# A change to a kernel

A Trainium2 kernel in raw Bass. Each change is traced through the code before it is run; then its result is given, and at the end why.

## The inputs

From the reference program:

~~~python
kernel_name = 'mk_adj_preln_d2_adj_r2_fd6dc4'
~~~

The reference program's inputs, by name, type and shape:

~~~text
x: float32 [8, 1024, 256]
adj: int32 [8, 1024, 1024]
L0_gnn_attn_w: float32 [3, 512]
L0_gnn_attn_b: float32 [3]
L0_gnn_W1: float32 [3, 256, 1024]
L0_gnn_b1: float32 [3, 1024]
L0_gnn_W2: float32 [3, 1024, 256]
L0_gnn_b2: float32 [3, 256]
L0_gnn_g1: float32 [3, 256]
L0_gnn_beta1: float32 [3, 256]
L0_gnn_g2: float32 [3, 256]
L0_gnn_beta2: float32 [3, 256]
L1_gnn_W: float32 [256, 256]
L1_gnn_a: float32 [512, 1]
~~~

## The kernel

This version passes the check below. Parts that the changes do not touch are left out, as marked.

~~~python
import math
from contextlib import ExitStack
import concourse.bass as bass
from concourse import mybir
P = 128
BATCH, N, D = 8, 1024, 256
LAYERS, FF = 3, 1024
NT = N // P
KD = D // P
FT = FF // P
HALF = N // 2
HT = NT // 2
# ... lines 13 to 15 left out
W_SCALE = 64.0
NF = 2 * FT
LAG = 2
GRING = 3
ORDER = [(0, 0), (1, 0), (0, 1), (1, 1), (0, 2), (2, 0), (0, 3), (1, 2), (2, 1), (3, 0), (1, 3), (2, 2),
         (3, 1), (4, 0), (2, 3), (3, 2), (4, 1), (5, 0), (3, 3), (4, 2), (5, 1), (6, 0), (4, 3), (5, 2),
         (7, 0), (6, 1), (5, 3), (7, 1), (6, 2), (7, 2), (6, 3), (7, 3)]
STEPS = len(ORDER)
STEP_OF = {gl: k for k, gl in enumerate(ORDER)}
# ... lines 25 to 27 left out
VERY_LATE = {1, 6, 24, 30, 31}
AHEAD = {11, 15, 19, 23, 27}
END = 24
def is_gat(k):
    return ORDER[k][1] == LAYERS
def ffn_index(k):
    return sum(not is_gat(i) for i in range(k))
def bank_uses(k):
# ... lines 36 to 60 stand in the diff
    if q >= STEPS:
        return dict(col=None, ct=None, s1=None, sj=None, row={}, units={}, shift={})
    v = variant(q)
    if v == "ahead":
# ... lines 65 to 79 stand in the diff
    x_v = x.rearrange("b (t p) d -> b p t d", p=P)
    out_v = out.rearrange("b (t p) d -> b p t d", p=P)
    adj_v = adj.rearrange("b (t p) n -> b p t n", p=P)
    w_scratch = nc.dram_tensor("w_scratch", (LAYERS, P, 4 * 2048), f16).ap()
    ctx = ExitStack()
    with ctx:
# ... lines 86 to 93 left out
        nms = sb("nms", [P, NT, N], bf16)
# ... lines 95 to 104 left out
        gb2 = sb("gb2", [P, 2, D])
# ... lines 106 to 114 left out
        identb = sb("identb", [P, P], bf16)
# ... lines 116 to 121 left out
        s1 = sb("s1", [P, NT])
# ... lines 123 to 156 left out
        RB = ps("RB", [P, N])
        TH = ps("TH", [P, KD, 2 * P])
        TP = ps("TP", [P, KD, 2 * P])
# ... lines 160 to 165 stand in the diff
        w0_ready = sem("w0_ready")
        w0_hi = sem("w0_hi")
        w0_lo = sem("w0_lo")
# ... lines 169 to 175 left out
        gb2_ready = sem("gb2_ready")
# ... lines 177 to 183 left out
        agg_done = sem("agg_done")
# ... lines 185 to 222 left out
        x_done = sem("x_done")
# ... lines 224 to 235 left out
        aff_done = [sem(f"aff_done{i}") for i in range(2)]
# ... lines 237 to 240 left out
        LN1, LN2, LNR, LNG = range(4)
# ... lines 242 to 254 left out
        def fi(k):
            return ffn_index(k)
# ... lines 257 to 260 left out
        GAT_STEP = {g: STEP_OF[(g, 3)] for g in range(BATCH)}
        block = ctx.enter_context(nc.Block())
        @block.sync
        def _(sp):
            def load_x(g):
                if g > 0:
                    sp.wait_ge(nm_done, 8 * (g - 1) + 1)
                for h in range(2):
                    sp.dma_start(xx[:, g % 3, HT * h:HT * (h + 1), 0:D],
                                 x_v[g][:, HT * h:HT * (h + 1), :]).then_inc(x0_ready, 16)
# ... lines 271 to 276 left out
            def load_gb(gb, g, beta, l, s):
                sp.dma_start(gb[:, 0, :], g[l].partition_broadcast(P)).then_inc(s, 16)
                sp.dma_start(gb[:, 1, :], beta[l].partition_broadcast(P)).then_inc(s, 16)
# ... lines 280 to 297 left out
            def start():
# ... lines 299 to 314 left out
                sp.dma_start(st1[0:LAYERS * FT, 1920:2048], b1.rearrange("l (f p) -> (l f) p", p=P))\
                    .then_inc(raw_ready, 16)
                sp.dma_start(st1[:, 0:LAYERS * D], b2.rearrange("l d -> (l d)").partition_broadcast(P))\
                    .then_inc(raw_ready, 16)
                sp.dma_start(hTf[:, 0:1024].bitcast(f32).rearrange("p (k d) -> p k d", k=KD),
                             gatW.rearrange("(k p) d -> p k d", p=P)).then_inc(raw_ready, 16)
                load_gb(gb1, g1, beta1, 0, gb1_ready)
# ... lines 322 to 330 stand in the diff
                        sp.wait_ge(nm_done, 8 * (max(r for a, r in RAW_AT.items() if a < k) + 1))
                        if gg > 0:
                            sp.wait_ge(out_done, 128 * gg)
                    else:
                        sp.wait_ge(nms_done, 8 * (GAT_STEP[5] + 1))
                        sp.wait_ge(x1_done, 8 * gg)
                    if gg > 0:
                        sp.wait_ge(dg_step, 9 * gg)
                    sp.dma_start(dgi[:, :], adj[gg].rearrange("i j -> (i j)")[0:N * N:N + 1]
# ... lines 340 to 345 stand in the diff
                        sp.wait_ge(agg_done, 8 * GAT_STEP[r - 3] + 8)
                        sp.wait_ge(out_done, 128 * (r - 2))
                    load_x(r)
# ... lines 349 to 363 left out
                else:
                    later = [i for i in range(k + 1, STEPS) if not is_gat(i)]
                    if later:
                        ln = layer(later[0])
                        sp.wait_ge(aff_done[0], 8 * fi(k) + 8)
                        load_gb(gb1, g1, beta1, ln, gb1_ready)
                        if layer(k) != ln:
# ... lines 371 to 373 left out
                            sp.wait_ge(f2_done, HT * fi(k) + HT)
# ... lines 375 to 381 left out
        def _(pool):
# ... lines 383 to 389 left out
            def constants():
# ... lines 391 to 405 left out
                pool.tensor_copy(identb[:, :], ident[:, :]).then_inc(const_ready, 1)
                pool.wait_ge(const_ready, 19)
            def ln_rstd(kind, i, j):
# ... lines 409 to 421 left out
            def affine(kind, k, t):
                gb, s = ((gb1, gb1_ready), (gb2, gb2_ready))[kind]
                v = xc[:, k % 2, t, :]
                o = (v, xx[:, slot(k), t, 0:D])[kind]
                n = 8 * fi(k) + t + 1
                if t == 0:
                    pool.wait_ge(s, 32 * (fi(k) + 1))
                pool.wait_ge(norm_done[kind], n)
                pool.tensor_tensor(out=v, in0=v, in1=gb[:, 0, :], op=ALU.mult).then_inc(mul_done[kind], 1)
                pool.wait_ge(mul_done[kind], n)
                pool.tensor_tensor(out=o, in0=v, in1=gb[:, 1, :], op=ALU.add).then_inc(aff_done[kind], 1)
# ... lines 433 to 441 left out
            def x1_add(g, t):
                if t == 0:
                    pool.wait_ge(x1_ready, 16 * (g + 1))
                pool.wait_ge(aff_done[1], 8 * fi(STEP_OF[(g, 2)]) + t + 1)
# ... lines 446 to 456 left out
            def ffn_step(k):
                i = fi(k)
                raw, gat = RAW_AT.get(k), GAT_AT.get(k)
                def x1_pair(j):
                    if gat is not None:
                        x1_add(gat, 2 * j)
                        x1_add(gat, 2 * j + 1)
                if k > 0 and not is_gat(k - 1):
                    tail(k - 1)
                if k + 1 in VERY_LATE and raw is not None:
                    for j in range(NT // 2):
                        ln_rstd(LNR, raw, j)
                        if j >= 1:
                            ln_rstd(LN1, i, j - 1)
                            affine(LN1, k, 2 * j - 2)
# ... lines 472 to 511 stand in the diff
                        if n in (3, 5, 7, 9):
                            self_edges(raw, n - 3)
                            self_edges(raw, n - 2)
                    if gat is not None and early and n in (1, 3, 5, 7):
                        ln_rstd(LNG, gat, n // 2)
                    if n == 11:
                        ln_rstd(LN2, i, 0)
# ... lines 519 to 538 left out
            def link(n, ins):
                ins.then_inc(b2_step, 1)
# ... lines 541 to 576 left out
        def _(act):
            def normalise(kind, k, t):
                i = fi(k) if kind in (LN1, LN2) else k
                act.wait_ge(nb_done[kind], 4 * i + t // 2 + 1)
                if kind in (LN1, LN2):
                    src = dst = xc[:, k % 2, t, :]
                elif kind == LNR:
                    src = dst = xx[:, k % 3, t, 0:D]
                else:
                    src, dst = x1_of(k)[:, t, :], xg[:, t % 2, :]
                    if t >= 2:
                        act.wait_ge(pt_done, 4 * k + t // 2)
                act.activation(dst, src, ACT.Relu if kind in (LNR, LNG) else ACT.Identity,
                               bias=nb[:, kind, t:t + 1], scale=rs[:, kind, t:t + 1])\
                   .then_inc(norm_done[kind], 1)
            def normalise_pair(kind, k, j):
                normalise(kind, k, 2 * j)
                normalise(kind, k, 2 * j + 1)
            def ht_high(k, j):
                act.wait_ge(ht_done, 4 * fi(k) + j + 1)
                if j == 0 and k == 0:
                    act.wait_ge(gw_step, 3)
                if j == 0 and k > 0 and is_gat(k - 1):
                    act.wait_ge(o_ready, 8 * (ORDER[k - 1][0] + 1))
                act.activation(hT[:, 0, :, 2 * P * j:2 * P * (j + 1)], TH[:, :, :], ACT.Copy)\
                   .then_inc(hth_done, 1)
# ... lines 603 to 619 left out
            def exps(q, u):
                h, jt = divmod(u, NT)
                act.wait_ge(x_done, 16 * q + u + 1)
                v = pw[:, jt, h * HALF:(h + 1) * HALF]
# ... lines 624 to 629 stand in the diff
                                   scale=-(1.0 - SLOPE)).then_inc(r2_done, 1)
                else:
                    act.activation(r2s[:, :], RB[:, :], ACT.Copy, scale=-(1.0 - SLOPE)).then_inc(r2_done, 1)
            def shifted_mask(q, it):
                act.wait_ge(cc_done, 2 * q + it // HT + 1)
                act.activation(nms[:, it, :], nm[:, slot(q), it, :], ACT.Identity, bias=cc[:, it:it + 1])\
                   .then_inc(nms_done, 1)
            def gat_pair(g, j):
                act.wait_ge(pt_done, 4 * g + j + 1)
                act.activation(xgT[:, 0, :, :], TP[:, :, :], ACT.Copy).then_inc(pth_done, 1)
            def gat_values(g, j):
                act.wait_ge(wh_done, 4 * g + j + 1)
                act.activation(xx[:, g % 3, 2 * j:2 * j + 2, 0:D], THf[:, :].rearrange("p (a d) -> p a d", a=2),
                               ACT.Copy, scale=1.0 / W_SCALE).then_inc(wv_done, 1)
# ... lines 644 to 652 left out
                act.activation(nm2[:, 4096:6144].bitcast(f16), nm2[:, 0:4096].bitcast(f32), ACT.Copy,
                               scale=W_SCALE).then_inc(piece_hi, 1)
# ... lines 655 to 675 stand in the diff
                raw, gat = RAW_AT.get(k), GAT_AT.get(k)
                early = k + 1 not in VERY_LATE
                opening(k)
                for t in range(NT):
                    if raw is not None and k + 1 in VERY_LATE and t % 2 == 1:
                        normalise_pair(LNR, raw, t // 2)
                    if t in (2, 4, 6):
# ... lines 683 to 715 stand in the diff
                        piece_high(2 * k + n // 9)
                    if tabs["s1"] == 8 + n:
                        r2_copy(k + 1)
                    shifts(k, 8 + n)
                    if raw is not None and early and n in (2, 4, 6, 8):
                        normalise_pair(LNR, raw, n // 2 - 1)
                    if k + 2 in AHEAD and n == 12:
# ... lines 723 to 734 left out
                    if n == 15:
                        normalise_pair(LN2, k, 1)
                closing(k)
            def gat_step(k):
                g = ORDER[k][0]
                tabs = prep_tables(k)
                gat = GAT_AT.get(k)
# ... lines 742 to 750 stand in the diff
                            normalise_pair(LNG, gat, 0)
                        if t == 6:
                            gat_pair(gat, 0)
                            normalise_pair(LNG, gat, 1)
                        if t == 7:
                            gat_values(gat, 0)
                            gat_pair(gat, 1)
# ... lines 758 to 783 left out
        def _(dve):
# ... lines 785 to 793 left out
            def residual1(k, t):
                i = fi(k)
                dve.wait_ge(agg_done, 8 * k + t + 1)
# ... lines 797 to 799 left out
                if t == 0 and k >= 2:
                    dve.wait_ge(aff_done[1], 8 * (i - 1) if is_gat(k - 1) else 8 * max(i - 1, 0))
# ... lines 802 to 806 left out
            def residual2(k, t):
                i = fi(k)
                dve.wait_ge(f2_done, HT * i + t // 2 + 1)
                dve.wait_ge(aff_done[0], 8 * i + t + 1)
                v = xc[:, k % 2, t, :]
                o = OB[(t % HT) // 2][:, (t % 2) * D:(t % 2 + 1) * D]
                ins = dve.scalar_tensor_tensor(out=v, in0=o, scalar=1.0 / W_SCALE, in1=v, op0=ALU.mult,
                                               op1=ALU.add)
                if t % 2 == 1:
                    ins.then_inc(ob_free, 1)
# ... lines 817 to 819 left out
            def scores(q, t):
# ... lines 821 to 826 left out
                else:
                    dve.wait_ge(aff_done[1], 8 * fi(STEP_OF[(g, l - 1)]) + t + 1)
# ... lines 829 to 841 left out
            def col(ins):
                col_count[0] += 1
                ins.then_inc(col_step, 1)
                return col_count[0]
            def columns(q):
                v = sc[:, q % 4, :, :]
                dve.wait_ge(si_done, scores_made[0])
                dve.wait_ge(sc_done, scores_made[0])
                n = col(dve.tensor_copy(c3[:, :, 0, :], v))
                dve.wait_ge(col_step, n)
                n = col(dve.tensor_tensor(out=cr[:, :, :], in0=v, in1=c3[:, :, 0, :], op=ALU.subtract))
                dve.wait_ge(col_step, n)
                n = col(dve.tensor_copy(c3[:, :, 1, :], cr[:, :, :]))
                dve.wait_ge(col_step, n)
                dve.tensor_tensor(out=c3[:, :, 2, :], in0=cr[:, :, :], in1=c3[:, :, 1, :],
                                  op=ALU.subtract).then_inc(c3_done, 1)
            def cT_copy(q):
                dve.wait_ge(ct_done, q + 1)
                dve.tensor_copy(cT[:, :], TPb[0:64, 0:P]).then_inc(cT_done, 1)
            def constants(q):
                l = layer(q)
                dve.tensor_scalar(sj8[:, q % 2, :], sc[:, q % 4, 0, :], 1.0 - SLOPE, None, ALU.mult)
                dve.tensor_scalar(sj2[:, q % 2, :], sc[:, q % 4, 0, :], SLOPE, None, ALU.mult)
                if l < LAYERS:
                    ins = dve.tensor_scalar(s1[:, :], sc[:, q % 4, 1, :], ab[:, l:l + 1], None, ALU.add)
                else:
                    ins = dve.tensor_copy(s1[:, :], sc[:, q % 4, 1, :])
                dve.wait_ge(col_step, col(ins))
# ... lines 870 to 885 left out
            def shift_columns(q, h):
                c = slice(HT * h, HT * (h + 1))
                dve.wait_ge(max_done, 8 * q + HT * (h + 1))
                if layer(q) == LAYERS:
                    dve.tensor_scalar(ef[:, ORDER[q][0] % 2, c], M[:, c], NOEDGE / 2, None, ALU.is_lt)
                n = col(dve.tensor_tensor(out=um[:, 0, c], in0=s1[:, c], in1=M[:, c], op=ALU.add))
                dve.wait_ge(col_step, n)
                n = col(dve.scalar_tensor_tensor(out=um[:, 1, c], in0=um[:, 0, c], scalar=SLOPE,
                                                 in1=um[:, 0, c], op0=ALU.mult, op1=ALU.max))
                dve.wait_ge(col_step, n)
                dve.tensor_tensor(out=cc[:, c], in0=s1[:, c], in1=um[:, 1, c], op=ALU.subtract)\
                   .then_inc(cc_done, 1)
# ... lines 898 to 907 stand in the diff
                cols = slice(2 * P * j, 2 * P * (j + 1))
                dve.tensor_tensor(out=hT[:, 1, :, cols], in0=TH[:, :, :], in1=hT[:, 0, :, cols],
                                  op=ALU.subtract).then_inc(htl_done, 1)
            def g_low(k, n):
                i = NF * fi(k) + n
# ... lines 913 to 928 left out
            def gat_statistics(g, j):
                dve.wait_ge(x1_done, 8 * g + 2 * j + 2)
                statistics(LNG, g, (2 * j, 2 * j + 1), x1_of(g))
            def gat_edges(g):
                dve.wait_ge(dg_ready, 16 * (g + 1))
                dve.tensor_scalar(dgm[:, :], dgi[:, :], 0.0, NOEDGE, ALU.is_equal, ALU.mult)\
                   .then_inc(dg_step, 1)
                dve.wait_ge(dg_step, 9 * g + 1)
                for t in range(NT):
                    d = nm[:, g % 3, t, t * P:(t + 1) * P]
                    dve.scalar_tensor_tensor(out=d, in0=ident[:, :], scalar=dgm[:, t:t + 1], in1=d,
                                             op0=ALU.mult, op1=ALU.add).then_inc(dg_step, 1)
            def gat_low(g, j):
                dve.wait_ge(pth_done, 4 * g + j + 1)
                dve.tensor_tensor(out=xgT[:, 1, :, :], in0=TP[:, :, :], in1=xgT[:, 0, :, :],
                                  op=ALU.subtract).then_inc(ptl_done, 1)
            def gat_sum(g):
                dve.wait_ge(cs_done, g + 1)
                dve.tensor_copy(csum[:, :], TPf[:, 0:D]).then_inc(csc_done, 1)
            def elu_a(k, t):
                g = ORDER[k][0]
                n = 8 * g + t + 1
                dve.wait_ge(agg_done, 8 * k + t + 1)
# ... lines 952 to 980 left out
            def mask_rows(q, tiles):
                for t in tiles:
                    row_max(q, t)
                    if t % HT == HT - 1:
                        shift_columns(q, t // HT)
            def tile_scores(k, at):
                if k == 0 or is_gat(k - 1) or next_of(k - 1) is None:
                    return
                if k + 1 in LATE:
                    tiles = {2: (4, 5), 3: (6, 7)}.get(at, ())
                else:
# ... lines 992 to 1001 stand in the diff
                if tabs["col"] == at:
                    columns(k + 1)
                if tabs["ct"] == at:
                    cT_copy(k + 1)
                    constants(k + 1)
                mask_rows(k + 1, tabs["row"].get(at, ()))
            def early_columns(k):
                if k + 2 < STEPS and variant(k + 2) == "early":
                    columns(k + 2)
            def finish(k):
                tabs = prep_tables(k)
# ... lines 1013 to 1019 left out
                mask_rows(q, tabs["row"].get(END, ()))
                for u in tabs["units"].get(END, ()):
                    score(q, u)
            def unit_scores(k, at):
                for u in prep_tables(k)["units"].get(at - 1, ()):
                    score(k + 1, u)
            def ffn_step(k):
# ... lines 1027 to 1061 stand in the diff
                    if n == 8:
                        residual2(k, 0)
                        residual2(k, 1)
                    if n == 9:
# ... lines 1066 to 1068 left out
                    prepare(k, 8 + n)
# ... lines 1070 to 1080 left out
                    if raw is not None:
                        if not early:
# ... lines 1083 to 1085 left out
                            if n == 3:
                                columns(k + 1)
                        else:
                            if n in (0, 2, 4, 6):
                                raw_statistics(raw, n // 2)
                            if n in (1, 3, 5, 7):
                                edges(raw, n - 1)
# ... lines 1093 to 1137 stand in the diff
                        if t == 3:
                            gat_edges(gat)
                        if t >= 4:
                            gat_statistics(gat, t - 4)
                        if t >= 6:
                            gat_low(gat, t - 6)
# ... lines 1144 to 1166 left out
            dve.wait_ge(aw_ready, 16 * (LAYERS + 2))
# ... lines 1168 to 1181 left out
            for k in range(STEPS):
                if is_gat(k):
                    gat_step(k)
                else:
                    ffn_step(k)
        @block.tensor
        def _(pe):
# ... lines 1189 to 1208 stand in the diff
                    pe.wait_ge(*th_after[-1])
                for i in range(2):
                    for d in range(KD):
                        ins = pe.transpose(TH[:, d, i * P:(i + 1) * P],
                                           xc[:, k % 2, 2 * j + i, d * P:(d + 1) * P], ident[:, :])
                ins.then_inc(ht_done, 1)
                th_after.append((htl_done, 4 * fi(k) + j + 1))
            def hidden(k, n):
# ... lines 1217 to 1223 left out
                if f == 0:
                    pe.wait_ge(htl_done, 4 * fi(k) + 2 * h + 2)
# ... lines 1226 to 1232 left out
                for kd in range(KD):
# ... lines 1234 to 1237 left out
                    ins = mm(o[:, :], wl, hT[:, 0, kd, cols], False, kd == KD - 1)
                ins.then_inc(f1_done, 1)
            def second(k, n):
                h, f = divmod(n, FT)
                i = NF * fi(k) + n
                for b in range(2):
# ... lines 1244 to 1251 left out
                    for c in range(2):
# ... lines 1253 to 1258 left out
                        ins = mm(o, gl, w2h, False, f == FT - 1 and c == 1)
                    if f == FT - 1:
                        ins.then_inc(f2_done, 1)
                if f < FT - 1:
                    ins.then_inc(s2_done, 1)
            def transpose_c(q):
                pe.wait_ge(c3_done, q + 1)
                if tp_after:
                    pe.wait_ge(*tp_after[-1])
                pe.transpose(TPb[0:64, 0:P], c3[:, :, :, :].rearrange("p v a t -> p (v a t)"),
                             identb[:, :]).then_inc(ct_done, 1)
                tp_after.append((cT_done, q + 1))
            def spread(v, done):
                for t in range(NT):
                    ins = mm(RB[:, t * P:(t + 1) * P], sel[32 * v:32 * v + 32, t, :],
                             cT[32 * v:32 * v + 32, :], True, True)
                ins.then_inc(done, 1)
# ... lines 1276 to 1298 stand in the diff
                for i in range(2):
                    for d in range(KD):
                        ins = pe.transpose(TP[:, d, i * P:(i + 1) * P], xg[:, i, d * P:(d + 1) * P],
                                           ident[:, :])
                ins.then_inc(pt_done, 1)
                tp_after.append((ptl_done, 4 * g + j + 1))
            def gat_product(g, j):
                pe.wait_ge(ptl_done, 4 * g + j + 1)
                pe.wait_ge(*th_after[-1])
                for i in range(2):
                    o = THf[:, i * D:(i + 1) * D]
                    rows = slice(i * P, (i + 1) * P)
                    for kd in range(KD):
                        mm(o, xgT[:, 0, kd, rows], gw[:, 0, kd, :], kd == 0, False)
                        mm(o, xgT[:, 0, kd, rows], gw[:, 1, kd, :], False, False)
                        ins = mm(o, xgT[:, 1, kd, rows], gw[:, 0, kd, :], False, kd == KD - 1)
                ins.then_inc(wh_done, 1)
                th_after.append((wv_done, 4 * g + j + 1))
            def gat_colsum(g):
                pe.wait_ge(wv_done, 4 * g + 4)
                pe.wait_ge(*tp_after[-1])
                for jt in range(NT):
                    ins = mm(TPf[:, 0:D], onesf[:, :], xx[:, g % 3, jt, 0:D], jt == 0, jt == NT - 1)
                ins.then_inc(cs_done, 1)
                tp_after.append((csc_done, g + 1))
            def prepare(k, at):
                tabs = prep_tables(k)
                if tabs["ct"] == at:
                    transpose_c(k + 1)
                if tabs["s1"] == at:
                    spread_s1(k + 1)
                if tabs["sj"] == at:
                    spread_sj(k + 1)
                for u in tabs["units"].get(at, ()):
# ... lines 1333 to 1356 stand in the diff
                    if k + 2 in AHEAD:
                        if n == 10:
                            transpose_c(k + 2)
                        if n == 11:
# ... lines 1361 to 1384 stand in the diff
                            gat_product(gat, t - 6)
                        if t >= 5:
                            gat_transpose(gat, t - 5)
                if gat is not None:
                    gat_product(gat, 2)
                    gat_transpose(gat, 3)
# ... lines 1391 to 1403 left out
            pe.transpose(THf[:, 0:LAYERS * FT], st1[0:LAYERS * FT, 1920:2048],
                         ident[0:LAYERS * FT, 0:LAYERS * FT]).then_inc(b1t_done, 1)
# ... lines 1406 to 1415 left out
def kernel(**inputs):
# ... lines 1417 to 1422 left out
    for name in _INS:
        a = _np.ascontiguousarray(inputs[name])
        arrays[f"in_{name}"] = a
        args.append(nc.dram_tensor(f"in_{name}", a.shape, _mybir.dt.from_np(a.dtype),
# ... lines 1427 to 1431 left out
~~~

## The check

Each version is built for the chip and then run in the instruction-level simulator with its race detector on. The run must end, and the outputs must be finite and agree with the reference within bounds. A version can fail by a data race, a semaphore race, a deadlock, NaN or inf, wrong values, a read of memory that it has not written, or a refusal by the build. The simulator fills memory that was never written with NaN and refuses most reads of bytes that still belong to an earlier tile.

## Change 1, to the kernel above

~~~diff
--- before.py
+++ after.py
@@ -36,25 +36,32 @@
     return sum(8 if is_gat(i) else 12 for i in range(k))
 def variant(q):
     return "late" if q in LATE else "very late" if q in VERY_LATE else "ahead" if q in AHEAD else "early"
+CARRY = {k for k in range(1, STEPS) if is_gat(k - 1) or k in VERY_LATE}
+GAT_FFN_LATE = {5, 29}
 MAX_FE = {2: (0,), 3: (1,), 4: (2,), 5: (3,), 6: (4, 5), 7: (6, 7)}
+MAX_FD = {3: (0, 1), 4: (2,), 5: (3, 4), 6: (5,), 7: (6, 7)}
 MAX_FL = {7: (0, 1), 8: (2, 3), 9: (4, 5), 10: (6, 7)}
 MAX_FV = {15: (0, 1), 16: (2, 3), 17: (4, 5), 18: (6, 7)}
-MAX_GE = {2: (0, 1), 3: (2, 3), 4: (4, 5), 5: (6, 7)}
+MAX_FG = {19: (0, 1), 20: (2, 3), 21: (4, 5), 22: (6, 7)}
+MAX_GE = {3: (0,), 4: (1, 2), 5: (3, 4), 6: (5, 6), 7: (7,)}
 MAX_AHEAD = {22: (0, 1), 23: (2, 3), END: (4, 5, 6, 7)}
 ALL8 = tuple(range(NT))
 ALL16 = tuple(range(2 * NT))
+TO12 = tuple(range(12))
 UNITS_FE = {9: (0, 1), **{8 + u: (u,) for u in range(2, 16)}}
 UNITS_FL = {12: (0, 1), 13: (2,), 14: (3,), 15: (4, 5), 16: (6,), 17: (7,), 18: (8, 9), 19: (10,),
             20: (11,), 21: (12, 13), 22: (14,), 23: (15,)}
-UNITS_FV = {19: (0, 1), 20: (2, 3), 21: (4, 5), 22: (6, 7), 23: (8, 9), END: (10, 11, 12, 13, 14, 15)}
+UNITS_FV = {19: (0, 1), 20: (2, 3), 21: (4, 5), 22: (6, 7), 23: (8, 9), END: (10, 11)}
+UNITS_FG = {23: (0, 1), END: (2, 3, 4, 5, 6, 7)}
 UNITS_FC = {9 + i: (2 * i, 2 * i + 1) for i in range(8)}
-UNITS_GE = {6: (0, 1), 7: (2, 3), END: tuple(range(4, 16))}
-UNITS_GA = {4: (0, 1), 5: (2, 3), 6: (4, 5), 7: (6, 7), END: tuple(range(8, 16))}
+UNITS_GE = {END: TO12}
+UNITS_GA = {3: (0, 1), 4: (2, 3), 5: (4, 5), 6: (6, 7), END: (8, 9, 10, 11)}
 SHIFT_FE = {7: (0, 1, 2, 3), 11: (4,), 12: (5,), 13: (6,), 14: (7,)}
 SHIFT_FL = {10: (0, 1), 11: (2, 3), 13: (4,), 14: (5,), 15: (6,), 16: (7,)}
 SHIFT_FV = {18: (0, 1), 19: (2, 3), 20: (4, 5), 21: (6, 7)}
+SHIFT_FG = {21: (0, 1), 22: (2, 3), END: (4, 5, 6, 7)}
 SHIFT_FC = {7: (0, 1, 2, 3), 9: (4, 5), 10: (6, 7)}
-SHIFT_GE = {5: (0, 1, 2, 3), 7: (4, 5, 6, 7)}
+SHIFT_GE = {6: (0, 1), 7: (2, 3), END: (4, 5, 6, 7)}
 SHIFT_GA = {0: (0, 1), 1: (2, 3), 2: (4, 5), 3: (6, 7)}
 def prep_tables(k):
     q = k + 1
@@ -65,15 +72,29 @@
         return dict(col=None, ct=None, s1=None, sj=None, row={}, units=UNITS_GA, shift=SHIFT_GA)
     if v == "early":
         if is_gat(k):
-            return dict(col=None, ct=-1, s1=0, sj=1, row=MAX_GE, units=UNITS_GE, shift=SHIFT_GE)
+            return dict(col=None, ct=0, s1=2, sj=3, row=MAX_GE, units=UNITS_GE, shift=SHIFT_GE)
+        if k in CARRY:
+            return dict(col=None, ct=0, s1=1, sj=3, row=MAX_FD, units=UNITS_FE, shift=SHIFT_FE)
         if q + 1 in AHEAD:
-            return dict(col=None, ct=-1, s1=0, sj=1, row=MAX_FE, units=UNITS_FC, shift=SHIFT_FC)
-        return dict(col=None, ct=-1, s1=0, sj=1, row=MAX_FE, units=UNITS_FE, shift=SHIFT_FE)
+            return dict(col=None, ct=0, s1=1, sj=2, row=MAX_FE, units=UNITS_FC, shift=SHIFT_FC)
+        return dict(col=None, ct=0, s1=1, sj=2, row=MAX_FE, units=UNITS_FE, shift=SHIFT_FE)
     if v == "late":
         return dict(col=3, ct=4, s1=5, sj=6, row=MAX_FL, units=UNITS_FL, shift=SHIFT_FL)
+    if k in GAT_FFN_LATE:
+        return dict(col=15, ct=16, s1=17, sj=18, row=MAX_FG, units=UNITS_FG, shift=SHIFT_FG)
     if not is_gat(k):
         return dict(col=None, ct=12, s1=13, sj=14, row=MAX_FV, units=UNITS_FV, shift=SHIFT_FV)
-    return dict(col=END, ct=END, s1=END, sj=END, row={END: ALL8}, units={END: ALL16}, shift={END: ALL8})
+    return dict(col=END, ct=END, s1=END, sj=END, row={END: ALL8}, units={END: TO12}, shift={END: ALL8})
+def carried(k):
+    if k not in CARRY:
+        return {}
+    if k - 1 in GAT_FFN_LATE:
+        return {0: (8, 9, 10, 11), 1: (12, 13), 2: (14, 15)}
+    return {0: (12, 13), 1: (14, 15)}
+def score_bank(q, u):
+    if q in CARRY and u in (8, 9, 12, 13, 14, 15):
+        return ("TH", "TP")[u % 2]
+    return ("R0", "R1")[u % 2]
 def build(nc, x, adj, attn_w, attn_b, W1, b1, W2, b2, g1, beta1, g2, beta2, gatW, gata, out):
     f32, f16, bf16, i32 = mybir.dt.float32, mybir.dt.float16, mybir.dt.bfloat16, mybir.dt.int32
     ALU, ACT = mybir.AluOpType, mybir.ActivationFunctionType
@@ -160,6 +181,7 @@
         THf = TH[:, :, :].rearrange("p a b -> p (a b)")
         TPf = TP[:, :, :].rearrange("p a b -> p (a b)")
         TPb = TPf.bitcast(bf16)
+        BANK = {"TH": THf, "TP": TPf, "R0": RB[:, 0:HALF], "R1": RB[:, HALF:N]}
         const_ready = sem("const_ready")
         aw_ready = sem("aw_ready")
         raw_ready = sem("raw_ready")
@@ -322,9 +344,6 @@
                 load_gb(gb2, g2, beta2, 0, gb2_ready)
             def step(k):
                 g, l = ORDER[k]
-                if l < LAYERS and k > 0:
-                    sp.wait_ge(aff_done[1], 8 * fi(k))
-                    load_gb(gb2, g2, beta2, l, gb2_ready)
                 if k in GAT_AT:
                     gg = GAT_AT[k]
                     if gg < 6:
@@ -340,6 +359,9 @@
                                  .rearrange("(t p) -> p t", p=P), allow_slow_non_contiguous=True)\
                         .then_inc(dg_ready, 16)
                     sp.dma_start(x1_of(gg), x_v[gg]).then_inc(x1_ready, 16)
+                if l < LAYERS and k > 0:
+                    sp.wait_ge(aff_done[1], 8 * fi(k))
+                    load_gb(gb2, g2, beta2, l, gb2_ready)
                 if k in RAW_AT:
                     r = RAW_AT[k]
                     if r >= 3:
@@ -472,40 +494,29 @@
                             affine(LN1, k, 2 * j - 1)
                         self_edges(raw, 2 * j)
                         self_edges(raw, 2 * j + 1)
-                elif k + 1 in VERY_LATE:
-                    x1_pair(0)
-                    x1_pair(1)
-                    ln_rstd(LN1, i, 0)
-                    affine(LN1, k, 0)
-                    affine(LN1, k, 1)
-                    x1_pair(2)
-                    x1_pair(3)
-                    ln_rstd(LNG, gat, 0)
-                    ln_rstd(LN1, i, 1)
-                    affine(LN1, k, 2)
-                    affine(LN1, k, 3)
-                    ln_rstd(LNG, gat, 1)
-                    ln_rstd(LNG, gat, 2)
-                    ln_rstd(LN1, i, 2)
-                    affine(LN1, k, 4)
-                    affine(LN1, k, 5)
-                    ln_rstd(LNG, gat, 3)
                 else:
                     for j in range(NT // 2 - 1):
                         ln_rstd(LN1, i, j)
                         affine(LN1, k, 2 * j)
                         affine(LN1, k, 2 * j + 1)
                         x1_pair(j)
-                ln_rstd(LN1, i, 3)
                 early = k + 1 not in VERY_LATE
+                if k in GAT_FFN_LATE:
+                    x1_pair(3)
+                    ln_rstd(LNG, gat, 0)
+                    ln_rstd(LNG, gat, 1)
                 for n in range(NF):
                     if n % 2 == 1:
                         g_low(k, n)
                     if n == 1:
+                        ln_rstd(LN1, i, 3)
                         affine(LN1, k, 6)
                         affine(LN1, k, 7)
                         if early:
                             x1_pair(3)
+                        if k in GAT_FFN_LATE:
+                            ln_rstd(LNG, gat, 2)
+                            ln_rstd(LNG, gat, 3)
                     if raw is not None and early:
                         if n in (1, 3, 5, 7):
                             ln_rstd(LNR, raw, n // 2)
@@ -624,6 +635,8 @@
                 act.activation(v, v, ACT.Exp, bias=sj2[:, q % 2, jt:jt + 1]).then_inc(exp_done, 1)
             def r2_copy(q):
                 act.wait_ge(row1_done, q + 1)
+                if q > 0:
+                    act.wait_ge(x_done, 16 * q)
                 l = layer(q)
                 if l < LAYERS:
                     act.activation(r2s[:, :], RB[:, :], ACT.Identity, bias=nab[:, l:l + 1],
@@ -655,21 +668,29 @@
             def opening(k):
                 tabs = prep_tables(k)
                 low = k > 0 and not is_gat(k - 1)
+                first = NT if k in CARRY else NT + 2
                 for u in range(NT, 2 * NT):
+                    if low and u in range(first, first + 4):
+                        normalise(LN2, k - 1, u - first + HT)
                     exps(k, u)
-                    if u == NT + 2 and tabs["s1"] == 0:
+                    if u == NT + 6 and tabs["s1"] == 1 and k not in CARRY:
                         r2_copy(k + 1)
-                    if low and u in (NT + 2, NT + 3, NT + 4, NT + 5):
-                        normalise(LN2, k - 1, u - (NT + 2) + HT)
             def shifts(k, at):
                 for it in prep_tables(k)["shift"].get(at, ()):
                     shifted_mask(k + 1, it)
             def closing(k):
                 if k + 1 < STEPS:
-                    if prep_tables(k)["s1"] == END:
+                    tabs = prep_tables(k)
+                    if tabs["s1"] == END:
                         r2_copy(k + 1)
+                    if k in GAT_FFN_LATE:
+                        for u in range(NT):
+                            exps(k + 1, u)
+                        shifts(k, END)
+                        return
                     shifts(k, END)
-                    for u in range(NT):
+                    done = [u for at, us in tabs["units"].items() if is_gat(k) and at < NT for u in us]
+                    for u in range(len(done), NT):
                         exps(k + 1, u)
             def ffn_step(k):
                 tabs = prep_tables(k)
@@ -683,33 +704,23 @@
                         normalise_pair(LN1, k, t // 2 - 1)
                     if t in (4, 6):
                         ht_high(k, t // 2 - 2)
-                    if tabs["s1"] == t and t > 0:
+                    if tabs["s1"] == t and (t > 1 or k in CARRY):
                         r2_copy(k + 1)
                     shifts(k, t)
-                    if gat is not None and not early:
-                        if t == 5:
-                            normalise_pair(LNG, gat, 0)
-                        if t == 6:
-                            gat_pair(gat, 0)
-                            normalise_pair(LNG, gat, 1)
-                        if t == 7:
-                            gat_values(gat, 0)
-                            gat_pair(gat, 1)
-                            normalise_pair(LNG, gat, 2)
+                    if t == 7 and k in GAT_FFN_LATE:
+                        normalise_pair(LNG, gat, 0)
                 for n in range(NF):
                     gelu(k, n)
-                    if gat is not None and not early:
-                        if n == 0:
-                            gat_values(gat, 1)
-                            gat_pair(gat, 2)
-                            normalise_pair(LNG, gat, 3)
-                        if n == 1:
-                            gat_values(gat, 2)
-                            gat_pair(gat, 3)
-                            gat_values(gat, 3)
                     if n == 1:
+                        ht_high(k, 2)
                         normalise_pair(LN1, k, 3)
-                        ht_high(k, 2)
+                    if k in GAT_FFN_LATE:
+                        if n in (1, 2, 3, 5):
+                            gat_pair(gat, (1, 2, 3, 5).index(n))
+                        if n in (1, 2, 3):
+                            normalise_pair(LNG, gat, n)
+                        if n in (2, 3, 5, 6):
+                            gat_values(gat, (2, 3, 5, 6).index(n))
                     if n == 4:
                         ht_high(k, 3)
                     if k < 2 and n in (3, 9):
@@ -742,9 +753,11 @@
                 opening(k)
                 for t in range(NT):
                     elu(g, t)
-                    if tabs["s1"] == t and t > 0:
+                    if tabs["s1"] == t:
                         r2_copy(k + 1)
                     shifts(k, t)
+                    for u in tabs["units"].get(t - 1, ()):
+                        exps(k + 1, u)
                     if gat is not None:
                         if t == 5:
                             act.wait_ge(max_done, 8 * k + 8)
@@ -898,10 +911,11 @@
             def score(q, u):
                 h, jt = divmod(u, NT)
                 half = slice(h * HALF, (h + 1) * HALF)
+                b = BANK[score_bank(q, u)]
                 dve.wait_ge(mt_done, 16 * q + u + 1)
                 dve.scalar_tensor_tensor(out=pw[:, jt, half], in0=r2s[:, half],
                                          scalar=sj8[:, q % 2, jt:jt + 1],
-                                         in1=RB[:, (u % 2) * HALF:(u % 2 + 1) * HALF],
+                                         in1=b,
                                          op0=ALU.max, op1=ALU.add).then_inc(x_done, 1)
             def ht_low(k, j):
                 dve.wait_ge(hth_done, 4 * fi(k) + j + 1)
@@ -992,10 +1006,6 @@
                     tiles = {2: (4,), 3: (5,), 4: (6,), 5: (7,)}.get(at, ())
                 for t in tiles:
                     scores(next_of(k - 1), t)
-            def before(k):
-                if prep_tables(k)["ct"] == -1:
-                    cT_copy(k + 1)
-                    constants(k + 1)
             def prepare(k, at):
                 tabs = prep_tables(k)
                 tile_scores(k, at)
@@ -1027,35 +1037,45 @@
                 raw, gat = RAW_AT.get(k), GAT_AT.get(k)
                 nxt = next_of(k)
                 early = k + 1 not in VERY_LATE
-                before(k)
                 for t in range(NT):
                     if t == 5:
                         ht_low(k, 0)
                     if t == 7:
                         ht_low(k, 1)
+                        prepare(k, 7)
                     residual1(k, t)
+                    for u in carried(k).get(t, ()):
+                        score(k, u)
                     if raw is not None and not early:
                         if t % 2 == 0:
                             raw_statistics(raw, t // 2)
                         edges(raw, t)
                     if k == 0 and t in (1, 3):
                         w0_low(t // 2)
-                    prepare(k, t)
-                    if gat is not None and not early:
-                        if t == 3:
-                            gat_edges(gat)
-                        if t in (4, 5, 6, 7):
-                            gat_statistics(gat, t - 4)
-                        if t in (6, 7):
-                            gat_low(gat, t - 6)
+                    if t < 7:
+                        prepare(k, t)
+                    if k in GAT_FFN_LATE and t in (5, 6):
+                        gat_statistics(gat, t - 5)
                 for n in range(NF):
                     if n % 2 == 0:
                         g_low(k, n)
-                    if gat is not None and not early and n in (0, 1):
-                        gat_low(gat, 2 + n)
+                    if k in GAT_FFN_LATE:
+                        if n == 0:
+                            gat_statistics(gat, 2)
+                            gat_statistics(gat, 3)
+                        if n == 5:
+                            ht_low(k, 3)
+                        if n in (1, 2, 3, 5):
+                            gat_low(gat, (1, 2, 3, 5).index(n))
+                        if n == 6:
+                            gat_edges(gat)
+                        if n in (3, 4, 6, 7):
+                            j = (3, 4, 6, 7).index(n)
+                            scores(GAT_STEP[gat], 2 * j)
+                            scores(GAT_STEP[gat], 2 * j + 1)
                     if n == 2:
                         ht_low(k, 2)
-                    if n == 5:
+                    if n == 5 and k not in GAT_FFN_LATE:
                         ht_low(k, 3)
                     if k < 2 and n in (5, 12):
                         piece_low(2 * k + n // 12)
@@ -1093,45 +1113,42 @@
                                 edges(raw, n)
                             if n >= 8:
                                 scores(RAW_STEP[raw], n - 8)
-                    if gat is not None:
-                        if not early:
-                            if n < 4:
-                                scores(GAT_STEP[gat], 2 * n)
-                                scores(GAT_STEP[gat], 2 * n + 1)
-                            if n == 3:
-                                columns(k + 1)
-                        else:
-                            if n in (0, 2, 4, 6):
-                                gat_statistics(gat, n // 2)
-                            if n in (5, 7, 9, 11):
-                                gat_low(gat, (n - 5) // 2)
-                            if n == 3:
-                                gat_edges(gat)
-                            if n >= 8:
-                                scores(GAT_STEP[gat], n - 8)
-                    if nxt is not None and n >= 14:
+                    if gat is not None and early:
+                        if n in (0, 2, 4, 6):
+                            gat_statistics(gat, n // 2)
+                        if n in (5, 7, 9, 11):
+                            gat_low(gat, (n - 5) // 2)
+                        if n == 3:
+                            gat_edges(gat)
+                        if n >= 8:
+                            scores(GAT_STEP[gat], n - 8)
+                    if nxt is not None and n >= 14 and k + 2 not in AHEAD:
                         scores(nxt, n - 14)
-                if gat is not None:
-                    gat_sum(gat)
-                early_columns(k)
                 for t in range(HT, NT):
                     residual2(k, t)
                 unit_scores(k, END)
                 statistics2(k, 2)
                 statistics2(k, 3)
+                if gat is not None:
+                    gat_sum(gat)
+                early_columns(k)
                 finish(k)
                 if nxt is not None:
+                    if k + 2 in AHEAD:
+                        scores(nxt, 0)
+                        scores(nxt, 1)
                     scores(nxt, 2)
                     scores(nxt, 3)
                 if k + 2 in AHEAD:
                     mask_rows(k + 2, MAX_AHEAD[END])
             def gat_step(k):
                 gat = GAT_AT.get(k)
-                before(k)
                 for t in range(NT):
                     elu_a(k, t)
                     if t >= 1:
                         elu_b(k, t - 1)
+                    for u in carried(k).get(t, ()):
+                        score(k, u)
                     prepare(k, t)
                     unit_scores(k, t)
                     if gat is not None:
@@ -1189,20 +1206,21 @@
             th_after, tp_after = [], []
             def mm(o, lhsT, rhs, first, last):
                 return pe.matmul(o, lhsT, rhs, start=first, stop=last)
-            def aggregate(k, t):
+            def aggregate(k, t, nodes=range(NT)):
                 s = slot(k)
                 u = bank_uses(k) + t
-                if u >= 2:
+                if u >= 2 and nodes[0] == 0:
                     pe.wait_ge(ob_free, u - 1)
                 o = OB[t % 2]
                 rows = slice(t * P, (t + 1) * P)
                 if t == HT:
                     pe.wait_ge(exp_done, 16 * k + 2 * NT)
-                for jt in range(NT):
+                for jt in nodes:
                     if t == 0:
                         pe.wait_ge(exp_done, 16 * k + jt + 1)
                     ins = mm(o[:, 0:D + 1], pw[:, jt, rows], xx[:, s, jt, 0:D + 1], jt == 0, jt == NT - 1)
-                ins.then_inc(agg_done, 1)
+                if nodes[-1] == NT - 1:
+                    ins.then_inc(agg_done, 1)
             def transpose_h(k, j):
                 pe.wait_ge(aff_done[0], 8 * fi(k) + 2 * j + 2)
                 if th_after:
@@ -1276,23 +1294,32 @@
             def spread_s1(q):
                 pe.wait_ge(cT_done, q + 1)
                 if q > 0:
-                    pe.wait_ge(x_done, 16 * q)
+                    pe.wait_ge(x_done, 16 * q - (4 if q - 1 in CARRY else 0))
                 spread(1, row1_done)
             def spread_sj(q):
                 pe.wait_ge(r2_done, q + 1)
                 spread(0, rowj_done)
             def unit(q, u):
                 h, jt = divmod(u, NT)
+                b = score_bank(q, u)
                 if u == 0:
                     pe.wait_ge(max_done, 8 * q + 8)
                 if u % NT == 0:
                     pe.wait_ge(nms_done, 8 * q + HT * (h + 1))
-                if u >= 2:
-                    pe.wait_ge(x_done, 16 * q + u - 1)
+                if b == "TH" and th_after:
+                    pe.wait_ge(*th_after[-1])
+                elif b == "TP":
+                    pe.wait_ge(*tp_after[-1])
+                elif u >= 2:
+                    pe.wait_ge(x_done, 16 * q + (u - 3 if q in CARRY and u in (10, 11) else u - 1))
                 for i in range(HT):
-                    c = (u % 2) * HALF + i * P
-                    ins = mm(RB[:, c:c + P], nms[:, HT * h + i, jt * P:(jt + 1) * P], identb[:, :], True, True)
+                    ins = mm(BANK[b][:, i * P:(i + 1) * P], nms[:, HT * h + i, jt * P:(jt + 1) * P],
+                             identb[:, :], True, True)
                 ins.then_inc(mt_done, 1)
+                if b == "TH":
+                    th_after.append((x_done, 16 * q + u + 1))
+                elif b == "TP":
+                    tp_after.append((x_done, 16 * q + u + 1))
             def gat_transpose(g, j):
                 pe.wait_ge(norm_done[LNG], 8 * g + 2 * j + 2)
                 pe.wait_ge(*tp_after[-1])
@@ -1333,24 +1360,19 @@
                     unit(k + 1, u)
             def ffn_step(k):
                 gat = GAT_AT.get(k)
-                early = k + 1 not in VERY_LATE
-                prepare(k, -1)
-                for t in range(NT):
+                early = gat is not None and k not in GAT_FFN_LATE
+                for t in range(NT - 1):
                     aggregate(k, t)
+                    for u in carried(k).get(t, ()):
+                        unit(k, u)
                     if t in (4, 6):
                         transpose_h(k, t // 2 - 2)
                     prepare(k, t)
-                    if gat is not None and not early:
-                        if t >= 6:
-                            gat_product(gat, t - 6)
-                        if t >= 5:
-                            gat_transpose(gat, t - 5)
-                for n in range(LAG):
-                    hidden(k, n)
-                    if gat is not None and not early:
-                        gat_product(gat, 2 + n)
-                        if n == 0:
-                            gat_transpose(gat, 3)
+                aggregate(k, NT - 1, range(HT))
+                hidden(k, 0)
+                hidden(k, 1)
+                aggregate(k, NT - 1, range(HT, NT))
+                prepare(k, NT - 1)
                 transpose_h(k, 2)
                 for n in range(NF):
                     prepare(k, 8 + n)
@@ -1361,24 +1383,29 @@
                             spread_s1(k + 2)
                         if n == 13:
                             spread_sj(k + 2)
+                    if k in GAT_FFN_LATE:
+                        if n in (1, 2, 4, 5):
+                            gat_product(gat, (1, 2, 4, 5).index(n))
+                        if n in (0, 1, 2, 4):
+                            gat_transpose(gat, (0, 1, 2, 4).index(n))
                     if n == 3:
                         transpose_h(k, 3)
-                    if gat is not None:
-                        if early and n in (5, 7, 9, 11):
-                            gat_product(gat, (n - 5) // 2)
-                        if early and n in (3, 5, 7, 9):
-                            gat_transpose(gat, (n - 3) // 2)
-                        if n == 14:
-                            gat_colsum(gat)
+                    if early and n in (5, 7, 9, 11):
+                        gat_product(gat, (n - 5) // 2)
+                    if early and n in (3, 5, 7, 9):
+                        gat_transpose(gat, (n - 3) // 2)
+                    if gat is not None and n == 14:
+                        gat_colsum(gat)
                     if n + LAG < NF:
                         hidden(k, n + LAG)
                     second(k, n)
                 prepare(k, END)
             def gat_step(k):
                 gat = GAT_AT.get(k)
-                prepare(k, -1)
                 for t in range(NT):
                     aggregate(k, t)
+                    for u in carried(k).get(t, ()):
+                        unit(k, u)
                     prepare(k, t)
                     if gat is not None:
                         if t >= 6:
~~~

### Trace

1. Diff in order.
- Tables: new `CARRY`, `GAT_FFN_LATE = {5, 29}`, `MAX_FD`, `MAX_FG`, `UNITS_FG`, `SHIFT_FG`; stages shift.
- `carried`, `score_bank`, `BANK`: late units go to TH and TP as well as R0 and R1.
- SP: the gb2 load moves after the GAT loads.
- Pool: the very-late GAT branch is replaced; ln_rstd(LN1, i, 3) moves to n == 1.
- ACT: r2_copy gains an x_done wait; opening, closing, ffn_step and gat_step are reordered (norm_done, pth_done, wv_done, hth_done).
- DVE: `score` reads BANK; `before` goes; `prepare(k, 7)` moves; GAT work of steps 5 and 29 is spread over n (ptl_done, htl_done).
- PE: the last aggregate is split around two hiddens; spread_s1 and unit get new waits; GAT transposes and products move into the n loop.

2. Which steps are in CARRY? In ORDER, layer 3 sits at 6, 10, 14, 18, 22, 26, 30, 31. With VERY_LATE, CARRY = {1, 6, 7, 11, 15, 19, 23, 24, 27, 30, 31}. For q in CARRY, u = 8, 12, 14 go to TH, 9, 13, 15 to TP, and 10, 11 to R0, R1. Unit 10 waits x_done 16q + 7, which covers u = 6, the last R0 user; unit 11 waits 16q + 8, covering u = 7. Both are exact.

3. May spread_s1 overwrite RB early with `16 * q - (4 if q - 1 in CARRY else 0)`? For q - 1 in CARRY the last RB users are u = 10, 11, so x_done 16(q-1) + 12 = 16q - 4 suffices. r2s is still read by scores 12 to 15, but r2_copy now waits x_done 16q before writing it. That closes.

4. Can a TP handoff in a carried FFN step stall? For k = 7: PE does aggregate 0, units 12, 13, then transpose_c(8), which waits x_done 16·7 + 14. DVE does residual1(7, 0), scores 12, 13, then cT_copy(8). Unit 15 waits cT_done 9, available before DVE's t = 1. No cycle.

5. The split aggregate: does hidden block it? hidden(k, 0) waits htl_done 4fi + 2. DVE issues ht_low(k, 1) at t == 7 before residual1(k, 7), so it does not need agg_done 8k + 8. The bank that hidden writes is in left-out lines. The split group's start flag is on jt = 0 and its stop on jt = 7; OB keeps its own pair.

6. SP's gb2 move: the load still waits aff_done[1] 8·fi(k), and the GAT loads ahead of it wait on earlier masks and outputs. No cycle shows there.

7. Now the moved GAT work in step k = 5 (gat 0, since step 6 is (0, 3)). PE issues `transpose_h(k, 2)` before the n loop, so th_after[-1] is `(htl_done, 4 * fi(k) + 3)`. Then, in program order:
- n = 0: gat_transpose(0, 0), then hidden(5, 2), second(5, 0).
- n = 1: `if n in (1, 2, 4, 5): gat_product` gives gat_product(0, 0); after it `if n in (0, 1, 2, 4)` gives gat_transpose(0, 1).

gat_product has `pe.wait_ge(ptl_done, 4 * g + j + 1)` = 1 and `pe.wait_ge(*th_after[-1])`, that is htl_done ≥ 4·fi(5) + 3. No FG unit uses TH before END, and transpose_h(k, 3) is issued only at n == 3, so that entry is still the last.

8. Who raises htl_done to 4·fi(5) + 3? Only ht_low increments it, and the third one is ht_low(5, 2). DVE order in the n loop:
- n = 1: gat_low(0, 0), which waits pth_done 1. ACT's gat_pair(0, 0) at n = 1 supplies that from pt_done 1. Thus ptl_done reaches 1.
- n = 2: g_low(5, 2), then in the GAT_FFN_LATE block `if n in (1, 2, 3, 5): gat_low(...)` is gat_low(0, 1), and only afterwards `if n == 2: ht_low(k, 2)`.

g_low(5, 2) can run: hidden(5, 2) was issued at PE's n = 0. So DVE arrives at gat_low(0, 1), which waits pth_done ≥ 2.

9. Can pth_done reach 2 without PE passing gat_product(0, 0)? gat_pair(0, 1), at ACT's n = 2, waits pt_done ≥ 2. pt_done's second increment is on gat_transpose(0, 1), placed behind gat_product(0, 0) on the PE stream. The circle is therefore:
- PE at gat_product(0, 0) waits htl_done for ht_low(5, 2);
- DVE at gat_low(0, 1), ahead of ht_low(5, 2), waits pth_done 2;
- ACT at gat_pair(0, 1) waits pt_done 2;
- that increment stands behind PE's blocked wait.

The Trainium skill says each engine has its own instruction stream and engines meet only through semaphores, so a wait at the head of a stream holds what follows. The partial reorder of TensorE pulls only weight loads ahead, not a transpose past a semaphore wait.

10. Might an unseen line raise htl_done earlier? The printed DVE code places ht_low(k, 0) at t == 5, (k, 1) at t == 7, (k, 2) at n == 2 and (k, 3) at n == 5; a fifth would break the `4 * fi(k)` count. The removed arrangement issued gat_product(gat, 0) at t >= 6 before transpose_h(k, 2) entered th_after, so no such edge existed.

11. A second suspicion: in gat step 6 the carried scores 12 to 15 stand behind `elu_b(k, t - 1)` on DVE, while ACT's opening runs exps up to 15 before elu(g, 0). Whether elu_b waits for ACT is in left-out lines, so this stays open.

12. Weighing: the bank reuse, r2s and handoff checks close. The cycle of steps 7 to 9 uses only printed lines, holds on every schedule, and is met in step 5. No data race or value fault is seen before it. The run is expected to hang there, in step 5 at the latest.

Verdict before the run: it deadlocks (chance of passing: 4 in 100).

### Result

The version deadlocked.

~~~text
DeadlockException: Deadlock detected!
simulate(): machine quiescent with 45 timeline(s) still parked — deadlock:
  core 0 I-11991: parked on SemWait { wait: SyncWait { sync_type: semaphore, id: 148, ant_name: Some("pth_done"), wait_mode: sem_ge_imm, wait_value: Some(2), wait_reg: None }, receive_overhead_ns: 7 }
  core 0 I-1598: parked on SemWait { wait: SyncWait { sync_type: semaphore, id: 144, ant_name: Some("ghi_done"), wait_mode: sem_ge_imm, wait_value: Some(84), wait_reg: None }, receive_overhead_ns: 35 }
[cut]
~~~

## Trying a fix

Steps 7 to 9 found it: pth_done 2 is DVE's gat_low(0, 1), ahead of ht_low(5, 2); ghi_done 84 is likely Pool's g_low(5, 3). The rest is cut. ht_low must come first. Step 11 likely hides the same cycle: gather GAT steps' carried units before elu_b.

~~~diff
--- before.py
+++ after.py
@@ -89,4 +89,6 @@
     if k not in CARRY:
         return {}
+    if is_gat(k):
+        return {0: tuple(range(8 if k - 1 in GAT_FFN_LATE else 12, 16))}
     if k - 1 in GAT_FFN_LATE:
         return {0: (8, 9, 10, 11), 1: (12, 13), 2: (14, 15)}
@@ -1060,4 +1062,6 @@
                     if n % 2 == 0:
                         g_low(k, n)
+                    if n == 2:
+                        ht_low(k, 2)
                     if k in GAT_FFN_LATE:
                         if n == 0:
@@ -1074,6 +1078,4 @@
                             scores(GAT_STEP[gat], 2 * j)
                             scores(GAT_STEP[gat], 2 * j + 1)
-                    if n == 2:
-                        ht_low(k, 2)
                     if n == 5 and k not in GAT_FFN_LATE:
                         ht_low(k, 3)
~~~

ht_low(5, 2) needs only ACT's n = 1 work, so gat_product(0, 0) proceeds and pt_done reaches 2; ht_low(k, 3) already precedes its gat_low. In steps 6, 30 and 31 all carried scores follow elu_a(k, 0), so ACT's opening can finish before any elu_b. Bank waits keep their order and counts. The remaining risk is a later fault hidden by this stop, in left-out waits or the AHEAD and final steps; passing is somewhat likelier than not. Chance of passing: 66 in 100.

The patched version passed the check.

The run confirms that `ht_low(k, 2)` ahead of `gat_low` breaks the circle. It does not show that the `carried` hunk was needed: neither hunk ran alone, and that one guesses at `elu_b`'s left-out lines. It gives up the spread of carried units over t = 1 and 2 in steps 6 and 30, and over t = 1 in step 31; delaying ACT's `exps` for them past `elu` might be another place. The try's sentence that bank waits keep their order is too wide: the carried units keep their order among themselves, but in step 6, where the tables for an early step 7 put `transpose_c(7)` at t = 0, units 13 and 15 now come before it on TP. The waits that unit 13 and `transpose_c(7)` take from `tp_after` change with that order. The patched version was not run on a chip.

## Why change 1 failed

A wait on `th_after[-1]` asks for the newest user of TH, so that user's release must not stand behind anything that needs the waiting matmul or what follows it. The rule comes from the code's waits and from the Trainium skill's big picture: each engine has its own stream, joined only by semaphores. Before the change, in steps 5 and 29, `gat_product(gat, 0)` stood ahead of `transpose_h(k, 2)`. A chip would hang too (not run).

The trace in hindsight. The forecast was right. Steps 7 to 9 decided it, and they hold. Step 4 rests on the left-out `LATE` when it takes `transpose_c(8)` at t = 0, and step 7 on the left-out `GAT_AT` for gat 0, which the result bears out. Step 5 leaves the bank of `hidden` open; the patched version passed with the split aggregate in place.

Step 11 stays open. The failing run stopped in step 5, and the patched version moved the carried scores ahead of every `elu_b` of their step. A second deadlock in step 6 would follow if `elu_b(k, 0)` waits for ACT's `elu(g, 0)`, since ACT's `opening` first needs scores that stand behind that `elu_b`, but no run tested it.

To carry over. When work that waits on a shared "last user" list is moved behind a new entry of that list, find the instruction that raises the entry's semaphore and check that nothing ahead of it on its own engine waits for the moved work or what follows it.
